# A change to a kernel

A Trainium2 kernel in raw Bass. Each change is traced through the code before it is run; then its result is given, and at the end why.

## The inputs

From the reference program:

~~~python
kernel_name = 'mk_decoder_preln_d2_seqx_r8_5e5c4a'
~~~

The reference program's inputs, by name, type and shape:

~~~text
x: float32 [4, 256, 256]
ctx_512: float32 [4, 256, 64]
L0_attn_q_w: float32 [2048, 256]
L0_attn_q_b: float32 [2048]
L0_attn_k_w: float32 [2048, 256]
L0_attn_k_b: float32 [2048]
L0_attn_v_w: float32 [2048, 256]
L0_attn_v_b: float32 [2048]
L0_attn_a_w: float32 [16, 256]
L0_attn_a_b: float32 [16]
L0_attn_b_w: float32 [16, 256]
L0_attn_b_b: float32 [16]
L0_attn_og_w: float32 [2048, 256]
L0_attn_o_w: float32 [256, 2048]
L0_attn_o_b: float32 [256]
L0_xattn_W_k: float32 [64, 64]
L0_xattn_b_k: float32 [64]
L0_xattn_ln_gamma: float32 [256]
L0_xattn_ln_beta: float32 [256]
L0_ffn_U: float32 [8, 256, 64]
L0_ffn_V: float32 [8, 64, 256]
L0_ffn_W1: float32 [256, 256]
L0_ffn_b1: float32 [256]
L0_ffn_W2: float32 [256, 8]
L0_ffn_b2: float32 [8]
L1_attn_Wqkv_w: float32 [768, 256]
L1_attn_Wqkv_b: float32 [768]
L1_attn_out_w: float32 [256, 256]
L1_attn_out_b: float32 [256]
L1_xattn_Wq: float32 [2048, 256]
L1_xattn_w_kc_q: float32 [16, 128, 192]
L1_xattn_w_kc_kv: float32 [16, 128, 64]
L1_xattn_W_qr: float32 [16, 192, 64]
L1_xattn_W_kr: float32 [16, 64, 64]
L1_xattn_Wo: float32 [256, 2048]
L1_ffn_w_gate: float32 [256, 8]
L1_ffn_w_gate_up: float32 [8, 256, 256]
L1_ffn_w_down: float32 [8, 128, 256]
L1_ffn_w_sh_gate_up: float32 [256, 1024]
L1_ffn_w_sh_down: float32 [512, 256]
~~~

## The kernel

This version passes the check below. Parts that the changes do not touch are left out, as marked.

~~~python
from contextlib import ExitStack, contextmanager
import concourse.bass as bass
from concourse import mybir
F32 = mybir.dt.float32
F32R = mybir.dt.float32r
ALU = mybir.AluOpType
ACT = mybir.ActivationFunctionType
AX_X = mybir.AxisListType.X
ds = bass.ds
P = 128
B, S, D = 4, 256, 256
T = B * S
NT = T // P
KT = D // P
TB = S // P
LN_EPS = 1e-5
H0, D0, CHUNK = 16, 128, 64
NORM_FLOOR = (1e-12 ** 2) * D0
XC = 64
# ... lines 20 to 39 left out
SF = SH6 // P
# ... lines 41 to 59 left out
        self.eng, self.sem, self.n, self.loop = eng, sem, 0, None
# ... lines 61 to 93 left out
        "b_w": tiles(g["L0_attn_b_w"].T),
# ... lines 95 to 124 left out
def constants(np):
# ... lines 126 to 131 left out
    sin_k, cos_k = tables(S, XC)
# ... lines 133 to 152 left out
def decoder(nc, a, out):
    with ExitStack() as kept:
# ... lines 155 to 158 left out
        def sem(name):
            return kept.enter_context(nc.semaphore(name))
        bank = [kept.enter_context(nc.psum_tensor(f"bank{n}", [P, 512], F32)) for n in range(8)]
        X = sb("X", [P, NT, D])
        HN = sb("HN", [P, NT, D])
        HT = sb("HT", [P, KT, T])
        ident = sb("ident", [P, P])
# ... lines 166 to 180 left out
        big = sb("big", [P, 16384])
# ... lines 182 to 185 left out
        work = sb("work", [P, 9216])
# ... lines 187 to 189 left out
        o_w = sb("o_w", [P, H0, D])
# ... lines 191 to 194 left out
        b_w = sb("b_w", [P, KT, H0])
        bb_row = sb("bb_row", [P, H0])
        ob_row = sb("ob_row", [P, D])
        mask = sb("mask", [P, P])
# ... lines 199 to 202 left out
        outT = big[:, :].rearrange("p (h t) -> p h t", h=H0)
        bt = big[:, (H0 - 1) * T:(H0 - 1) * T + 6 * NT * H0].rearrange("p (n c) -> p n c", n=6)
        qkT = work[:, 0:2 * T].rearrange("p (n t) -> p n t", n=2)
        qk_tok = [work[:, 2 * T:3 * T].rearrange("p (t c) -> p t c", t=4), HN[:, 0:NT // 2, :]]
        attn = work[:, 3 * T:4 * T].rearrange("p (t i) -> p t i", t=NT)
        v_tok = work[:, 4 * T:6 * T].rearrange("p (j t d) -> p j t d", j=2, t=NT)
# ... lines 209 to 233 stand in the diff
        x_e = work[:, 1024:2048].rearrange("p (n t j) -> p n t j", n=2, t=TB)
        x_oT = work[0:XC, 2048:2560].rearrange("p (n i) -> p n i", n=2)
        x_stat = sb("x_stat", [P, TB, 6])
# ... lines 237 to 286 left out
        AB = bank[1][:, :].rearrange("p (m t) -> p m t", m=KT)
# ... lines 288 to 297 left out
        LQ = bank[0:2]
# ... lines 299 to 316 left out
        EY = [bank[n][:, :].rearrange("p (t d) -> p t d", t=TB) for n in (3, 6)]
        ES = bank[4:6]
        EL = bank[2][:, 0:NT * E6].rearrange("p (t e) -> p t e", t=NT)
        with ExitStack() as early:
            H_hi, H_lo = passing(early, "H_hi", [P, KT, T], F32R), passing(early, "H_lo", [P, KT, T], F32R)
# ... lines 322 to 352 left out
            return of_shared[:, u, :] if u < SF else of_experts[:, u - SF, :]
        ld_x = [sem(f"ld_x{b}") for b in range(B)]
        ld_c = sem("ld_c")
        ld_1 = sem("ld_1")
        ld_w = sem("ld_w")
        ld_b = [sem(f"ld_b{j}") for j in range(2)]
        h_hi = sem("h_hi")
        h_lo = sem("h_lo")
        w_hi = sem("w_hi")
        w_lo = sem("w_lo")
# ... lines 363 to 367 left out
        ln_h = sem("ln_h")
        ln_tr = sem("ln_tr")
        ln_ht = sem("ln_ht")
        x_bias = sem("x_bias")
        bt_mm = sem("bt_mm")
        bt_abs = sem("bt_abs")
# ... lines 374 to 379 left out
        gate_ok = sem("gate_ok")
# ... lines 381 to 390 left out
        pv_mm = sem("pv_mm")
        outT_ok = sem("outT_ok")
# ... lines 393 to 398 stand in the diff
        ld_g = sem("ld_g")
        ld_p = sem("ld_p")
# ... lines 401 to 404 left out
        kvt_mm = sem("kvt_mm")
        kvt_ok = sem("kvt_ok")
        kvn_mm = sem("kvn_mm")
        kvn_ok = sem("kvn_ok")
        lat_ok = sem("lat_ok")
        lat_mm = sem("lat_mm")
        latT_ok = sem("latT_ok")
# ... lines 412 to 499 left out
        def _(sp):
            for b in range(B):
# ... lines 502 to 521 stand in the diff
                    sp.wait_ge(w_lo, 2 * i + j)
# ... lines 523 to 528 stand in the diff
            for dst, src in ((f_w1[:], "f_w1"), (f_b1[:], "f_b1"), (f_w2[:], "f_w2"), (f_sel[:], "f_sel"), (f_v, "f_v"), (f_u, "f_u")):
                sp.dma_start(dst, a[src]).then_inc(ld_3, 16)
            sp.dma_start(f_b2[:, :], a["f_b2"].partition_broadcast(P)).then_inc(ld_3, 16)
            for dst, src in ((a_w, "a_w"), (a_b, "a_b"), (a_par, "a_par"), (a_ow, "a_ow"), (e_gate, "e_gate")):
                sp.dma_start(dst[:], a[src]).then_inc(ld_4, 16)
            for dst, src in ((aob_row, "aob"), (e_rev, "e_rev")):
                sp.dma_start(dst[:, :], a[src].partition_broadcast(P)).then_inc(ld_4, 16)
# ... lines 536 to 539 left out
            for dst, src in ((qr_T, "qr_T"), (kr_T, "kr_T")):
                sp.dma_start(dst, a[src]).then_inc(ld_g, 16)
            sp.dma_start(wq, a["wq"]).then_inc(ld_a, 16)
            for dst, src in ((kc_kv, "kc_kv"), (wo_T, "wo_T")):
                sp.dma_start(dst, a[src]).then_inc(ld_p, 16)
# ... lines 545 to 552 left out
            for b in range(B):
                sp.wait_ge(ey_ok, E6 * b + E6)
                sp.dma_start(ov[:, TB * b:TB * b + TB, :], X[:, TB * b:TB * b + TB, :]).then_inc(s_out, 16)
            sp.wait_ge(s_out, 16 * B)
        @block.gpsimd
        def _(pool):
            nc.gpsimd.memset(half[:, :], -0.5).then_inc(consts, 1)
            pool.wait_ge(consts, 1)
            def ln_power(s, b, place=None):
                at = TB * b if place is None else place
                pool.wait_ge(ln_ve, ln_before(s, b) + 1)
                nc.gpsimd.tensor_tensor(ln_r[:, at:at + TB], ln_var[:, at:at + TB], half[:, 0:TB],
                                        ALU.pow).then_inc(ln_pw, 1)
            def weights_lo(h, j, src):
# ... lines 567 to 596 stand in the diff
            def similarity_power(b):
                pool.wait_ge(xs_ve, b + 1)
                nc.gpsimd.tensor_tensor(x_v[:, 1, :], x_v[:, 0, :], half[:, 0:TB], ALU.pow).then_inc(xs_pw, 1)
            ln_power(1, 0)
            ln_power(1, 1)
            similarity_power(0)
            ln_power(2, 0)
            similarity_power(1)
            ln_power(1, 2)
            ln_power(2, 1)
# ... lines 607 to 616 left out
            nc.gpsimd.memset(work[:, 2560:4672], 0.0).then_inc(consts, 1)
            pool.wait_ge(ln_h, 4 * B)
            pool.wait_ge(ld_4, 16 * 7)
            nc.gpsimd.tensor_tensor(X[:, :, :], X[:, :, :], aob_row[:, :].unsqueeze(1).broadcast_to([P, NT, D]),
                                    ALU.add).then_inc(x_bias, 1)
            def normalise(K):
                pool.wait_ge(as_rc, K + 1)
                for n in (2 * K, 2 * K + 1):
                    nc.gpsimd.tensor_tensor(a_p[:, n % 6], a_p[:, n % 6],
                                            a_rc[:, n % 6, :].unsqueeze(2).broadcast_to([P, TB, S]), ALU.mult).then_inc(ap_ok, 1)
            def latent_input_lo(b):
                pool.wait_ge(xh_ok, b + 1)
                pool.wait_ge(ln_ht, ln_before(4, b) + 1)
                cols = slice(b * S, b * S + S)
                nc.gpsimd.tensor_tensor(x_lo[:, :, cols], HT[:, :, cols], x_hi[:, :, cols].bitcast(F32), ALU.subtract).then_inc(xl_ok, 1)
            def fused_lo(p, k):
                pool.wait_ge(ah_ok, KT * p + k + 1)
                nc.gpsimd.tensor_tensor(A_lo[:, p % 2, k, :], A[:, p, k, :], A_hi[:, p % 2, k, :].bitcast(F32), ALU.subtract).then_inc(al_ok, 1)
# ... lines 635 to 643 left out
            def rotated(n):
# ... lines 645 to 648 left out
                nc.gpsimd.tensor_tensor(l_rot[:, 2, :], l_pr[:, 4, :], l_pr[:, 5, :], ALU.add).then_inc(lb_add, 1)
# ... lines 650 to 655 left out
            def layer_norm_lo(b):
                pool.wait_ge(e_hi, b + 1)
                cols = slice(b * S, b * S + S)
                nc.gpsimd.tensor_tensor(E_lo[:, :, cols], HT[:, :, cols], E_hi[:, :, cols].bitcast(F32), ALU.subtract).then_inc(e_lo, 1)
# ... lines 660 to 665 left out
            def shared_down_lo(n):
                pool.wait_ge(ds_hi, 1)
                nc.gpsimd.tensor_tensor(shared_lo[:, n], e_sdn[:, n], shared_hi[:, n].bitcast(F32), ALU.subtract).then_inc(ds_lo, 1)
            latent_input_lo(B - 2)
            pool.wait_ge(lat_r, 1)
            nc.gpsimd.tensor_tensor(lat_lo[:, :], latT[:, :], lat_hi[:, :].bitcast(F32), ALU.subtract).then_inc(lat_r, 1)
# ... lines 672 to 690 left out
            pool.wait_ge(ln_h, ln_before(5, 1) + 1)
# ... lines 692 to 698 left out
            pool.wait_ge(ln_h, ln_before(5, 3) + 1)
# ... lines 700 to 702 left out
        def _(v):
            link = Chain(v, dve)
            def ln_stats(s, b, place=None):
                at = TB * b if place is None else place
                two = slice(at, at + TB)
                for i in range(TB):
                    ins = nc.vector.bn_stats(ln_stat[:, at + i, :], X[:, ds(TB * b + i, 1), :].rearrange("p o c -> p (o c)"))
                link(ins)
                if place is not None:
                    nc.vector.memset(ln_none[:, :], 0.0)
                for i in range(TB):
                    ins = nc.vector.bn_aggr(ln_mv[:, at + i, :], ln_stat[:, at + i, :])
                link(ins)
                nc.vector.tensor_scalar(ln_var[:, two], ln_mv[:, two, 1], LN_EPS, None, ALU.add).then_inc(ln_ve, 1)
            def ln_apply(s, b, place=None):
                at = TB * b if place is None else place
                two = slice(at, at + TB)
                v.wait_ge(ln_pw, ln_before(s, b) + 1)
                link(nc.vector.scalar_tensor_tensor(out=ln_t[:, two], in0=ln_r[:, two], scalar=-0.5, in1=ln_r[:, two],
                                                    op0=ALU.mult, op1=ALU.mult))
                link(nc.vector.tensor_tensor(ln_t[:, two], ln_t[:, two], ln_var[:, two], ALU.mult))
                link(nc.vector.scalar_tensor_tensor(out=ln_rstd[:, two], in0=ln_t[:, two], scalar=1.5, in1=ln_r[:, two],
                                                    op0=ALU.add, op1=ALU.mult))
                for i in range(TB):
                    ins = nc.vector.tensor_scalar(HN[:, at + i:at + i + 1, :], X[:, ds(TB * b + i, 1), :],
                                                  ln_mv[:, at + i, 0:1], ln_rstd[:, at + i:at + i + 1],
                                                  ALU.subtract, ALU.mult)
                ins.then_inc(ln_h, 1)
# ... lines 731 to 755 stand in the diff
                                        ALU.max).then_inc(ss_read, 1)
            def scale_of(g, j, a):
# ... lines 758 to 761 left out
                link(nc.vector.scalar_tensor_tensor(out=norm_r[:, j, a, :], in0=norm[:, 2, a, :], scalar=1.5,
                                                    in1=norm[:, 1, a, :], op0=ALU.add, op1=ALU.mult))
                nc.vector.tensor_tensor(qk_tok[a][:, :, 0:D0], qk_tok[a][:, :, 0:D0],
                                        norm_r[:, j, a, 0:4].unsqueeze(2).broadcast_to([P, 4, D0]), ALU.mult).then_inc(qs_ok, 1)
# ... lines 766 to 775 left out
            def take_gate(h, j, n):
                v.wait_ge(tanh_done, 2 * h + n + 1)
                half_head = gate[:, j, 512 * n:512 * n + 512]
                nc.vector.scalar_tensor_tensor(out=half_head, in0=half_head, scalar=1.0, in1=GT[n], op0=ALU.add,
                                               op1=ALU.mult).then_inc(gate_ok, 1)
# ... lines 781 to 785 left out
            def take_tile(h, j, t, after, bias_after):
                if t == 0:
                    v.wait_ge(ld_b[j], 16 * bias_after + 16)
# ... lines 789 to 791 left out
                nc.vector.tensor_tensor(qk_tok[t // 4][:, t % 4, :], PJ[t % 3][:, 0:2 * D0], qkv_b[:, j, 0:2 * D0],
                                        ALU.add).then_inc(qkv_ok, 1)
                nc.vector.tensor_tensor(v_tok[:, j, t, :], PJ[t % 3][:, 2 * D0:3 * D0], qkv_b[:, j, 2 * D0:3 * D0],
                                        ALU.add).then_inc(pj_read, 1)
# ... lines 796 to 813 stand in the diff
                if after:
                    for n in range(2):
                        gate_out(h - 1, 1 - j, n)
                else:
                    take_gate(h, j, 1)
# ... lines 819 to 826 stand in the diff
            nc.vector.tensor_tensor(c, z, m, ALU.max).then_inc(bt_abs, 1)
            v.wait_ge(bt_abs, 1)
            v.wait_ge(bt_exp, 1)
            nc.vector.tensor_scalar(w, u, 1.0, None, ALU.add).then_inc(bt_w, 1)
            v.wait_ge(bt_w, 1)
            link(nc.vector.tensor_scalar(c, w, -1.0, None, ALU.add))
            link(nc.vector.tensor_tensor(c, u, c, ALU.subtract))
# ... lines 834 to 838 left out
            link(nc.vector.tensor_tensor(beta[:, :, :].rearrange("p t h -> p (t h)"), c, lw, ALU.add))
# ... lines 840 to 844 left out
            weigh_keys(H0 - 1, 1)
            for n in range(2):
# ... lines 847 to 852 stand in the diff
                if b >= 2:
                    v.wait_ge(xs_exp, b - 1)
# ... lines 855 to 860 left out
                nc.vector.tensor_scalar(x_v[:, 0, :], x_mv[:, :, 1], X0_EPS, None, ALU.add).then_inc(xs_ve, 1)
# ... lines 862 to 887 left out
            def mixture(b):
# ... lines 889 to 893 left out
                nc.vector.tensor_tensor(lg, lg, f_st[:, 0, :].unsqueeze(2).broadcast_to(wide), ALU.subtract).then_inc(fl_ex, 1)
# ... lines 895 to 897 left out
                nc.vector.tensor_tensor(al, ex, f_st[:, 2, :].unsqueeze(2).broadcast_to(wide), ALU.mult).then_inc(fl_al, 1)
# ... lines 899 to 904 left out
            def add_mixture(b):
                v.wait_ge(fo_mm, b + 1)
                nc.vector.tensor_tensor(X[:, TB * b:TB * b + TB, :], X[:, TB * b:TB * b + TB, :], FO, ALU.add).then_inc(fo_read, 1)
                v.wait_ge(fo_read, b + 1)
            def add_out(t):
                v.wait_ge(o_mm, t + 1)
                nc.vector.tensor_tensor(X[:, t, :], X[:, t, :], bank[t % 2][:, 0:D], ALU.add).then_inc(o_read, 1)
# ... lines 912 to 915 left out
            v.wait_ge(x_bias, 1)
# ... lines 917 to 965 left out
            def value_rows(b):
                v.wait_ge(av_tr, b + 1)
                for n in range(TB * KT):
                    src = bank[1][:, n * P:n * P + P].rearrange("p (g o c) -> p o g c", g=4, o=2)
# ... lines 970 to 972 left out
            def attend_rows(K):
                b, k = divmod(K, PAIRS)
                for n in (2 * K, 2 * K + 1):
# ... lines 976 to 978 left out
                    if 1 <= K <= ALL and n == 2 * K:
                        two = slice((2 * K - 2) % 6, (2 * K - 2) % 6 + 2)
# ... lines 981 to 992 left out
            def attend_self(b):
                v.wait_ge(ao_mm, b + 1)
                xb = X[:, ds(TB * b, TB), :]
                src = AB if b < B - 1 else AB_last
# ... lines 997 to 1012 left out
            def rope_mixed(n):
                i = TILES * n + 2
                v.wait_ge(lb_mm, i + 1)
                src = LQ[i % 2][:, :].rearrange("p (b s) -> p b s", b=2)
# ... lines 1017 to 1033 left out
            def row_scale(s):
                two = slice(2 * s % 4, 2 * s % 4 + 2)
# ... lines 1036 to 1087 left out
            def route_logits():
                v.wait_ge(er_mm, B)
                link(nc.vector.tensor_reduce(mx, EL, AX_X, ALU.max))
                nc.vector.tensor_tensor(lg, EL, mx.unsqueeze(2).broadcast_to(wide), ALU.subtract).then_inc(er_sub, 1)
# ... lines 1092 to 1108 left out
            def down_weights_lo(n):
                v.wait_ge(d_hi, n + 1)
                nc.vector.tensor_tensor(down_lo[:, 4 * n:4 * n + 4], e_dn[:, 4 * n:4 * n + 4],
                                        down_hi[:, 4 * n:4 * n + 4].bitcast(F32), ALU.subtract).then_inc(d_lo, 1)
            def gated_lo(U, n):
                v.wait_ge(ea_hi, U + 1)
                nc.vector.tensor_tensor(act_lo[:, n % 3], e_act[:, n % 2], act_hi[:, n % 3].bitcast(F32),
                                        ALU.subtract).then_inc(ea_lo, 1)
# ... lines 1117 to 1180 left out
        @block.scalar
        def _(act):
            def ln_columns(s, b, src):
                act.wait_ge(ln_tr, ln_before(s, b) + 1)
                nc.scalar.copy(HT[:, :, ds(S * b, S)], src[:, :].rearrange("p (k t) -> p k t", k=KT)).then_inc(ln_ht, 1)
            def weights_hi(h, j, after, src=w_new):
                act.wait_ge(ld_w, 16 * h + 16)
# ... lines 1188 to 1205 stand in the diff
                act.wait_ge(qkv_ok, NT * h + t + 1)
                for n in range(2):
                    ins = nc.scalar.activation(sq_out[:, n, :], qk_tok[t // 4][:, t % 4, n * D0:n * D0 + D0], ACT.Square,
                                               accum_out=sumsq[:, j, t // 4, n, t % 4:t % 4 + 1])
                ins.then_inc(sq_ok, 1)
            def columns(h, n):
                act.wait_ge(tq_mm, 4 * h + n + 1)
                nc.scalar.copy(qkT[:, :, n * S:n * S + S], TQ).then_inc(tq_ok, 1)
            def gate_tanh(h, j, n):
                act.wait_ge(gate_mm, 2 * h + n + 1)
                nc.scalar.activation(gate[:, j, 512 * n:512 * n + 512], GT[n], ACT.Tanh, scale=0.5).then_inc(tanh_done, 1)
            def head_columns(h, j, after, more):
                for t in range(NT):
# ... lines 1219 to 1242 stand in the diff
            act.wait_ge(bt_w, 1)
            nc.scalar.activation(lw, w, ACT.Ln).then_inc(bt_ln, 1)
            head_columns(1, 1, 1, True)
            with nc.scalar.Fori(1, H0 // 2 - 1) as i:
                for j in range(2):
                    head_columns(2 * i + j, j, 2, True)
            head_columns(H0 - 2, 0, 2, True)
# ... lines 1250 to 1255 stand in the diff
            def context_exp(b):
                n = b % 2
                act.wait_ge(xs_nm, b + 1)
                for t in range(TB):
                    ins = nc.scalar.activation(x_e[:, n, t, :], x_sim[:, n, t, :], ACT.Exp, bias=x_nm[:, n, t:t + 1],
# ... lines 1261 to 1267 left out
            def ranks(b, n):
                act.wait_ge(fx_mm, 2 * b + n + 1)
                nc.scalar.copy(f_vx[:, 2 * n:2 * n + 2, :], FX[n]).then_inc(fx_ok, 1)
# ... lines 1271 to 1273 left out
            def mixture_columns(b):
                act.wait_ge(fa_tr, b + 1)
                nc.scalar.copy(f_aT, FT).then_inc(fa_T, 1)
# ... lines 1277 to 1341 left out
            def next_columns(b, kind):
# ... lines 1343 to 1347 left out
                elif kind == 1:
                    for o in range(2):
                        for m in range(KT):
                            ins = nc.scalar.activation(a_k[b % 2][:, o, m, :], AB[:, m, :], ACT.Identity,
                                                       bias=a_bs[:, 2 + 2 * o + m:3 + 2 * o + m], scale=a_par[:, o:o + 1])
# ... lines 1353 to 1360 left out
            def context_columns(b, m):
                act.wait_ge(ac_mm, KT * b + m + 1)
                nc.scalar.copy(a_cT[:, m, :], AC[:, m, :]).then_inc(ac_T, 1)
            def attend_exps(K):
                b, k = divmod(K, PAIRS)
                if 2 <= K <= ALL + 1:
                    act.wait_ge(at_mm, 2 * (K - 2) + 1)
                    nc.scalar.copy(a_pT[:, 2 * ((K - 2) % 4)], AT[0]).then_inc(at_ev, 1)
                for n in (2 * K, 2 * K + 1):
                    if K < ALL:
                        act.wait_ge(as_nm, n + 1)
                        for t in range(TB):
                            ins = nc.scalar.activation(a_p[:, n % 6, t, :], AS[n % 4][:, t, :], ACT.Exp,
                                                       bias=a_nm[:, n % 6, t:t + 1], accum_out=a_sum[:, n % 6, t:t + 1])
# ... lines 1375 to 1385 left out
            def latent_columns(b, src):
                act.wait_ge(ln_tr, ln_before(4, b) + 1)
                nc.scalar.copy(x_hi[:, :, S * b:S * b + S], src[:, :].rearrange("p (k t) -> p k t", k=KT)).then_inc(xh_ok, 1)
                nc.scalar.copy(HT[:, :, S * b:S * b + S], src[:, :].rearrange("p (k t) -> p k t", k=KT)).then_inc(ln_ht, 1)
            def fused_hi(p, k):
                if p >= 2:
                    act.wait_ge(lb_mm, TILES * last_use(p - 2) + TILES)
                nc.scalar.copy(A_hi[:, p % 2, k, :], A[:, p, k, :]).then_inc(ah_ok, 1)
# ... lines 1394 to 1396 left out
            def query_hi(n):
                act.wait_ge(lu_mm, n + 1)
                for j in range(2):
                    at = slice(XC * j, XC * j + XC)
                    nc.scalar.copy(l_u[at, n % 2, j, :], LU[at, :]).then_inc(lu_hi, 1)
# ... lines 1402 to 1409 left out
            def turned(s, j):
                act.wait_ge(lt_mm, 2 * s + j + 1)
                nc.scalar.copy(l_pT[:, j], LT[j]).then_inc(lt_ok, 1)
            def attended(s):
                p, b = step(s)
                act.wait_ge(lv_mm, s + 1)
                nc.scalar.copy(l_cT[:, p, b * S:b * S + S], LC[:, s % 2, :]).then_inc(lc_ok, 1)
            def layer_norm_hi(b):
                ln_columns(5, b, LNB[b])
                act.wait_ge(ln_ht, ln_before(5, b) + 1)
                nc.scalar.copy(E_hi[:, :, b * S:b * S + S], HT[:, :, b * S:b * S + S]).then_inc(e_hi, 1)
            def unit_hi(u):
                nc.scalar.copy(unit_part(u, UE_hi, US_hi), unit_weights(u)).then_inc(u_hi, 1)
            nc.scalar.copy(lat_hi[:, :], latT[:, :]).then_inc(lat_r, 1)
            latent_columns(B - 1, bank[3])
            query_hi(0)
            for s in range(STEPS + 2):
# ... lines 1427 to 1440 left out
                if s == 6:
                    act.wait_ge(ld_s, 16)
                    nc.scalar.copy(shared_hi[:, :, :], e_sdn[:, :, :]).then_inc(ds_hi, 1)
# ... lines 1444 to 1456 left out
            def down_weights_hi(n):
                nc.scalar.copy(down_hi[:, 4 * n:4 * n + 4], e_dn[:, 4 * n:4 * n + 4]).then_inc(d_hi, 1)
            def gated_hi(U, n, after):
# ... lines 1460 to 1462 left out
                nc.scalar.copy(act_hi[:, n % 3], e_act[:, n % 2]).then_inc(ea_hi, 1)
# ... lines 1464 to 1487 left out
        def _(pe):
            mm = nc.tensor.matmul
            def ln_turn(s, b, dst, place=None, behind=1):
                if s or b >= 2:
                    pe.wait_ge(ln_ht, ln_before(s, b) - behind)
                pe.wait_ge(ln_h, ln_before(s, b) + 1)
                for t in range(TB):
                    for k in range(KT):
                        ins = nc.tensor.transpose(dst[:, k * S + t * P:k * S + t * P + P],
                                                  HN[:, (TB * b if place is None else place) + t, k * P:k * P + P],
# ... lines 1498 to 1515 stand in the diff
                if not after and t % TB == 0:
                    pe.wait_ge(h_lo, t // TB + 1)
                if t >= 3 or after:
                    pe.wait_ge(pj_read, NT * h + (t - 3 if t >= 3 else (-2, -1, -3)[t]) + 1)
                cols = slice(t * P, t * P + P)
                for k in range(KT):
                    for m, (x_part, w_part) in enumerate(((H_hi, W_hi), (H_hi, W_lo), (H_lo, W_hi))):
                        ins = mm(PJ[t % 3][:, 0:3 * D0], x_part[:, k, cols], w_part[:, j, k, 0:3 * D0],
                                 start=(k == 0 and m == 0), stop=(k == KT - 1 and m == 2))
# ... lines 1525 to 1535 stand in the diff
                                 start=(k == 0 and m == 0), stop=(k == KT - 1 and m == 2))
                ins.then_inc(gate_mm, 1)
            def turn_queries(h, n, after):
# ... lines 1539 to 1541 left out
                for c in range(2):
                    for t in range(2):
                        ins = nc.tensor.transpose(TQ[:, c, t * P:t * P + P],
                                                  qk_tok[n // 2][:, 2 * (n % 2) + t, c * D0:c * D0 + D0], ident[:, :])
# ... lines 1546 to 1556 stand in the diff
                    ins.then_inc(sc_mm, 1)
            def values(g, j, n, last):
                if last:
                    pe.wait_ge(outT_ok, 2 * g - 2 + n + 1)
                else:
                    pe.wait_ge(gate_ok, 2 * g + 2 + n + 1)
                pe.wait_ge(masked, 2 * g + n + 1)
                for t in range(4 * n, 4 * n + 4):
                    ins = mm(OV[n][:, t % 4, :], v_tok[:, j, t, :], attn[:, t, :], start=True, stop=True)
                ins.then_inc(pv_mm, 1)
# ... lines 1567 to 1576 stand in the diff
                        scores(h - 1, after > 1)
                    if t == 6:
                        turn_queries(h, 0, after)
# ... lines 1580 to 1600 stand in the diff
                    head(2 * i + j, j, 2)
            def context_product(b):
                pe.wait_ge(ln_ht, ln_before(1, b) + 1)
                for k in range(KT):
                    ins = mm(XO[0:XC, 0:S], kv[:, TB * b + k, :], HT[:, k, b * S:b * S + S],
# ... lines 1606 to 1625 left out
            def ffn_hidden(b):
                pe.wait_ge(ln_ht, ln_before(2, b) + 1)
# ... lines 1628 to 1705 left out
            def project(b, kind):
                if kind:
                    pe.wait_ge(a_ok, 3 * b + kind)
                elif not b:
                    pe.wait_ge(ln_ht, ln_before(3, 0) + 1)
                else:
                    pe.wait_ge(av_ok, b)
                    pe.wait_ge(ln_ht, 4 * B + max(0, b - 2))
# ... lines 1714 to 1740 left out
            out_heads(1, H0 // 2, last_head)
            pe.wait_ge(outT_ok, 2 * H0)
# ... lines 1743 to 1748 stand in the diff
            context_product(0)
            out_tile(3, 1)
            context_similarity(0)
# ... lines 1752 to 1950 left out
            def expert_up(b, u, after):
# ... lines 1952 to 1958 left out
                for gu in range(2):
                    for k in range(KT):
                        w_hi, w_lo = unit_part(u, UE_hi, US_hi), unit_part(u, UE_lo, US_lo)
# ... lines 1962 to 2020 left out
            def expert_down(b, u, after):
# ... lines 2022 to 2031 left out
                for t in range(TB):
                    dst = ES[t][:, 0:D] if u < SF else EY[(u - SF) % 2][:, t, :]
# ... lines 2034 to 2070 left out
~~~

## The check

Each version is built for the chip and then run in the instruction-level simulator with its race detector on. The run must end, and the outputs must be finite and agree with the reference within bounds. A version can fail by a data race, a semaphore race, a deadlock, NaN or inf, wrong values, a read of memory that it has not written, or a refusal by the build. The simulator fills memory that was never written with NaN and refuses most reads of bytes that still belong to an earlier tile.

## Change 1, to the kernel above

~~~diff
--- before.py
+++ after.py
@@ -209,25 +209,25 @@
         gate = work[:, 6 * T:8 * T].rearrange("p (j t) -> p j t", j=2)
         qkv_b = work[:, 8 * T + 256:9 * T].rearrange("p (j c) -> p j c", j=2)
         w_new = HN[:, NT // 2:NT, :].rearrange("p t d -> p (t d)")
-        w_first = o_w[:, 0:KT * 4 * D0 // D, :].rearrange("p h d -> p (h d)")
+        w_first, w_second = [o_w[:, 4 * n:4 * n + 4, :].rearrange("p h d -> p (h d)") for n in range(2)]
         sq_out = sb("sq_out", [P, 2, D0])
         PJ = bank[0:3]
         TQ = bank[3][:, :].rearrange("p (n t) -> p n t", n=2)
         SC = [b[:, :].rearrange("p (t i) -> p t i", t=4) for b in bank[4:6]]
         OV = [b[:, :].rearrange("p (t d) -> p t d", t=4) for b in bank[6:8]]
         GT = [b[:, :] for b in bank[6:8]]
-        PRB = bank[6][:, 0:NT * H0]
-        ctx_tok = work[:, 3 * T:3 * T + NT * XC].rearrange("p (t c) -> p t c", t=NT)
-        ctxT = work[0:XC, 2 * T:3 * T]
+        PRB = bank[4][:, 0:NT * H0]
+        ctx_tok = HN[:, NT // 2:NT // 2 + 2, :].rearrange("p t (n c) -> p (t n) c", c=XC)
+        ctxT = big[0:XC, 8 * T:9 * T]
         wk_T = sb("wk_T", [XC, XC])
         bk_col = sb("bk_col", [XC, 1])
         bk_row = sb("bk_row", [P, XC])
         kvT = sb("kvT", [XC, T])
         kv = sb("kv", [P, NT, XC])
-        cos_k = work[:, 0:2 * XC].rearrange("p (t c) -> p t c", t=TB)
-        sin_k = work[:, 2 * XC:4 * XC].rearrange("p (t c) -> p t c", t=TB)
-        rot_k = work[:, 4 * XC:4 * XC + NT * XC].rearrange("p (t c) -> p t c", t=NT)
-        lat2 = work[:, 5 * T:6 * T].rearrange("p (t c) -> p t c", t=NT)
+        cos_k = HN[:, NT - 2, 0:2 * XC].rearrange("p (t c) -> p t c", t=TB)
+        sin_k = HN[:, NT - 2, 2 * XC:4 * XC].rearrange("p (t c) -> p t c", t=TB)
+        rot_k = work[:, 0:NT * XC].rearrange("p (t c) -> p t c", t=NT)
+        lat2 = work[:, 3 * T:4 * T].rearrange("p (t c) -> p t c", t=NT)
         lat = sb("lat", [P, NT, XC])
         latT = sb("latT", [P, T])
         x_sim = work[:, 0:1024].rearrange("p (n t j) -> p n t j", n=2, t=TB)
@@ -393,6 +393,7 @@
         o_mm = sem("o_mm")
         o_read = sem("o_read")
         ld_cx = sem("ld_cx")
+        ld_k = sem("ld_k")
         ld_2 = sem("ld_2")
         ld_3 = sem("ld_3")
         ld_4 = sem("ld_4")
@@ -502,20 +503,19 @@
                 sp.dma_start(X[:, TB * b:TB * b + TB, :], xv[:, TB * b:TB * b + TB, :]).then_inc(ld_x[b], 16)
                 if b == 0:
                     sp.dma_start(ident[:, :], a["ident"]).then_inc(ld_c, 16)
-            sp.dma_start(w_first, a["w_head"][0]).then_inc(ld_w, 16)
-            for dst, src in ((ctxT, "ctxT"), (wk_T[:, :], "wk_T"), (bk_col[:, :], "bk"), (ctx_tok, "ctx"),
-                             (cos_k, "cos_k"), (sin_k, "sin_k")):
+                if b == 1:
+                    sp.dma_start(w_first, a["w_head"][0]).then_inc(ld_w, 16)
+            sp.dma_start(qkv_b[:, 0], a["qkv_b"][0].partition_broadcast(P)).then_inc(ld_b[0], 16)
+            sp.dma_start(b_w[:], a["b_w"]).then_inc(ld_1, 16)
+            sp.dma_start(bb_row[:, :], a["bb"].partition_broadcast(P)).then_inc(ld_1, 16)
+            sp.dma_start(w_second, a["w_head"][1]).then_inc(ld_w, 16)
+            for dst, src in ((ctxT, "ctxT"), (wk_T[:, :], "wk_T"), (bk_col[:, :], "bk")):
                 sp.dma_start(dst, a[src]).then_inc(ld_cx, 16)
             sp.dma_start(bk_row[:, :], a["bk"].rearrange("c o -> (c o)").partition_broadcast(P)).then_inc(ld_cx, 16)
-            for dst, src in ((b_w, "b_w"), (mask, "mask")):
-                sp.dma_start(dst[:], a[src]).then_inc(ld_1, 16)
-            for dst, src in ((bb_row, "bb"), (ob_row, "ob")):
-                sp.dma_start(dst[:, :], a[src].partition_broadcast(P)).then_inc(ld_1, 16)
-            for j in range(2):
-                sp.dma_start(qkv_b[:, j], a["qkv_b"][j].partition_broadcast(P)).then_inc(ld_b[j], 16)
-            sp.wait_ge(ln_tr, B)
-            sp.dma_start(w_new, a["w_head"][1]).then_inc(ld_w, 16)
-            sp.wait_ge(w_lo, 1)
+            sp.dma_start(mask[:, :], a["mask"]).then_inc(ld_1, 16)
+            sp.dma_start(qkv_b[:, 1], a["qkv_b"][1].partition_broadcast(P)).then_inc(ld_b[1], 16)
+            sp.dma_start(ob_row[:, :], a["ob"].partition_broadcast(P)).then_inc(ld_1, 16)
+            sp.wait_ge(w_lo, 2)
             sp.dma_start(o_w[:], a["o_w"]).then_inc(ld_o, 16)
             with nc.sync.Fori(1, H0 // 2) as i:
                 for j in range(2):
@@ -523,6 +523,9 @@
                     sp.dma_start(w_new, a["w_head"][2 * i + j]).then_inc(ld_w, 16)
                     sp.wait_ge(pj_read, 2 * NT * i - NT + NT * j)
                     sp.dma_start(qkv_b[:, j], a["qkv_b"][2 * i + j].partition_broadcast(P)).then_inc(ld_b[j], 16)
+            sp.wait_ge(w_lo, H0)
+            for dst, src in ((ctx_tok, "ctx"), (cos_k, "cos_k"), (sin_k, "sin_k")):
+                sp.dma_start(dst, a[src]).then_inc(ld_k, 16)
             sp.wait_ge(pj_mm, NT * H0)
             for dst, src in ((gam_row, "gam"), (bet_row, "bet")):
                 sp.dma_start(dst[:, :], a[src].partition_broadcast(P)).then_inc(ld_2, 16)
@@ -567,30 +570,30 @@
                 pool.wait_ge(w_hi, h + 1)
                 nc.gpsimd.tensor_tensor(W_lo[:, j].rearrange("p k c -> p (k c)"), src,
                                         W_hi[:, j].bitcast(F32).rearrange("p k c -> p (k c)"), ALU.subtract).then_inc(w_lo, 1)
-            for b in range(B):
-                ln_power(0, b)
-                if b == 2:
-                    weights_lo(0, 0, w_first)
-            for b in range(B):
-                pool.wait_ge(h_hi, b + 1)
-                nc.gpsimd.tensor_tensor(H_lo[:, :, b * S:b * S + S], HT[:, :, b * S:b * S + S],
-                                        H_hi[:, :, b * S:b * S + S].bitcast(F32), ALU.subtract).then_inc(h_lo, 1)
-            pool.wait_ge(ln_h, B)
-            pool.wait_ge(ld_1, 16 * 4)
-            nc.gpsimd.tensor_tensor(X[:, :, :], X[:, :, :], ob_row[:, :].unsqueeze(1).broadcast_to([P, NT, D]),
-                                    ALU.add).then_inc(x_bias, 1)
+            ln_power(0, 0)
+            ln_power(0, 1)
+            weights_lo(0, 0, w_first)
+            ln_power(0, 2)
+            ln_power(0, 3)
+            def add_bias(t):
+                return nc.gpsimd.tensor_tensor(X[:, ds(t, 1), :].rearrange("p o d -> p (o d)"),
+                                               X[:, ds(t, 1), :].rearrange("p o d -> p (o d)"), ob_row[:, :], ALU.add)
             def norm_power(h, a):
                 pool.wait_ge(ss_read, 2 * h + a + 1)
                 nc.gpsimd.tensor_tensor(norm[:, 1, a, :], norm[:, 0, a, :], half[:, 0:NT], ALU.pow).then_inc(ss_pow, 1)
             norm_power(0, 0)
             pool.wait_ge(qs_ok, 1)
-            weights_lo(1, 1, w_new)
+            weights_lo(1, 1, w_second)
+            pool.wait_ge(ln_h, B)
+            pool.wait_ge(ld_1, 16 * 4)
             with nc.gpsimd.Fori(0, H0 // 2 - 1) as i:
                 for j in range(2):
                     norm_power(2 * i + j, 1)
                     norm_power(2 * i + j + 1, 0)
                     pool.wait_ge(qs_ok, 4 * i + 2 * j + 3)
                     weights_lo(2 * i + j + 2, j, w_new)
+                add_bias(i)
+            add_bias(NT - 1).then_inc(x_bias, 1)
             norm_power(H0 - 2, 1)
             norm_power(H0 - 1, 0)
             norm_power(H0 - 1, 1)
@@ -731,25 +734,23 @@
             def ln_rows(s, b, place=None):
                 ln_stats(s, b, place)
                 ln_apply(s, b, place)
-            for b in range(B):
+            def input_stats(b):
                 v.wait_ge(ld_x[b], 16)
-                ln_rows(0, b)
-            v.wait_ge(ld_cx, 16 * 7)
-            v.wait_ge(kvn_mm, 1)
-            nc.vector.tensor_tensor(kv[:, :, :], bank[3][:, :].rearrange("p (t c) -> p t c", t=NT),
-                                    bk_row[:, :].unsqueeze(1).broadcast_to([P, NT, XC]), ALU.add).then_inc(kvn_ok, 1)
-            hf = XC // 2
-            for b in range(B):
-                two = slice(TB * b, TB * b + TB)
-                nc.vector.tensor_tensor(rot_k[:, two, 0:hf], ctx_tok[:, two, hf:XC], sin_k[:, :, 0:hf], ALU.mult)
-                nc.vector.tensor_tensor(rot_k[:, two, hf:XC], ctx_tok[:, two, 0:hf], sin_k[:, :, hf:XC], ALU.mult)
-                ins = nc.vector.tensor_tensor(lat[:, two, :], ctx_tok[:, two, :], cos_k, ALU.mult)
-            link(ins)
-            link(nc.vector.tensor_tensor(lat[:, :, :], lat[:, :, :], rot_k, ALU.add))
-            for j in range(2):
-                ins = nc.vector.tensor_copy(lat2[:, :, j * XC:j * XC + XC], lat[:, :, :])
-            ins.then_inc(lat_ok, 1)
-            v.wait_ge(ld_1, 16 * 4)
+                ln_stats(0, b)
+            def input_lo(b):
+                v.wait_ge(h_hi, b + 1)
+                cols = slice(b * S, b * S + S)
+                nc.vector.tensor_tensor(H_lo[:, :, cols], bank[6 + b % 2][:, :].rearrange("p (k t) -> p k t", k=KT),
+                                        H_hi[:, :, cols].bitcast(F32), ALU.subtract).then_inc(h_lo, 1)
+            input_stats(0)
+            input_stats(1)
+            ln_apply(0, 0)
+            ln_apply(0, 1)
+            input_stats(2)
+            input_lo(0)
+            input_lo(1)
+            input_stats(3)
+            ln_apply(0, 2)
             def norms_of(g, j, a):
                 v.wait_ge(sq_ok, NT * g + 4 * a + 4)
                 nc.vector.tensor_scalar(norm[:, 0, a, :], sumsq[:, j, a].rearrange("p n t -> p (n t)"), NORM_FLOOR, None,
@@ -796,18 +797,27 @@
             def head_rows(h, j, after, pairs):
                 for t in range(NT):
                     take_tile(h, j, t, after, pairs)
+                    if not after and t == 1:
+                        input_lo(2)
+                        ln_apply(0, 3)
+                    if not after and t == 4:
+                        input_lo(3)
                     if after and t == 1:
                         scale_of(h - 1, 1 - j, 1)
                         weigh_keys(h - 1, 1 - j)
                         take_gate(h, j, 0)
                     if t == 3:
                         norms_of(h, j, 0)
-                        if not after:
-                            take_gate(h, j, 0)
                     if t == 4:
                         if after:
                             take_gate(h, j, 1)
                         scale_of(h, j, 0)
+                        if after == 1:
+                            v.wait_ge(kvn_mm, 1)
+                            nc.vector.tensor_tensor(kv[:, :, :], bank[5][:, :].rearrange("p (t c) -> p t c", t=NT),
+                                                    bk_row[:, :].unsqueeze(1).broadcast_to([P, NT, XC]), ALU.add).then_inc(kvn_ok, 1)
+                    if not after and t == 5:
+                        take_gate(h, j, 0)
                     if after and t == 5:
                         for n in range(2):
                             mask_scores(h - 1, 1 - j, n)
@@ -819,8 +829,8 @@
                 norms_of(h, j, 1)
             head_rows(0, 0, 0, 0)
             z, m, u, w, lw, c = [bt[:, n, :] for n in range(6)]
+            v.wait_ge(ld_1, 16 * 4)
             v.wait_ge(bt_mm, 1)
-            v.wait_ge(ld_1, 16 * 4)
             link(nc.vector.tensor_tensor(z.rearrange("p (t h) -> p t h", t=NT), PRB.rearrange("p (t h) -> p t h", t=NT),
                                          bb_row[:, :].unsqueeze(1).broadcast_to([P, NT, H0]), ALU.add))
             link(nc.vector.tensor_scalar(m, z, -1.0, None, ALU.mult))
@@ -847,6 +857,17 @@
                 mask_scores(H0 - 1, 1, n)
             for n in range(2):
                 gate_out(H0 - 1, 1, n)
+            v.wait_ge(ld_k, 16 * 3)
+            hf = XC // 2
+            ctx_b, lat_b, rot_b = [w.rearrange("p (b t) c -> p b t c", b=B) for w in (ctx_tok, lat[:, :, :], rot_k)]
+            sin_b, cos_b = [w.unsqueeze(1) for w in (sin_k, cos_k)]
+            nc.vector.tensor_tensor(rot_b[:, :, :, 0:hf], ctx_b[:, :, :, hf:XC], sin_b[:, :, :, 0:hf].broadcast_to([P, B, TB, hf]), ALU.mult)
+            nc.vector.tensor_tensor(rot_b[:, :, :, hf:XC], ctx_b[:, :, :, 0:hf], sin_b[:, :, :, hf:XC].broadcast_to([P, B, TB, hf]), ALU.mult)
+            link(nc.vector.tensor_tensor(lat_b, ctx_b, cos_b.broadcast_to([P, B, TB, XC]), ALU.mult))
+            link(nc.vector.tensor_tensor(lat[:, :, :], lat[:, :, :], rot_k, ALU.add))
+            for j in range(2):
+                ins = nc.vector.tensor_copy(lat2[:, :, j * XC:j * XC + XC], lat[:, :, :])
+            ins.then_inc(lat_ok, 1)
             def similarity(b):
                 n = b % 2
                 v.wait_ge(xs_mm, b + 1)
@@ -1188,18 +1209,23 @@
                 if after:
                     act.wait_ge(pj_mm, NT * h - NT)
                 nc.scalar.copy(W_hi[:, j].rearrange("p k c -> p (k c)"), src).then_inc(w_hi, 1)
-            for b in range(B):
-                if b == 1:
-                    weights_hi(0, 0, False, w_first)
-                if b == 2:
-                    act.wait_ge(ld_cx, 16 * 7)
-                    for n in range(2):
-                        act.wait_ge(kvt_mm, n + 1)
-                        nc.scalar.activation(kvT[:, 512 * n:512 * n + 512], bank[n][0:XC, :], ACT.Identity,
-                                             bias=bk_col[:, :]).then_inc(kvt_ok, 1)
+            def input_hi(b):
+                act.wait_ge(ln_tr, b + 1)
+                nc.scalar.copy(H_hi[:, :, b * S:b * S + S], bank[6 + b % 2][:, :].rearrange("p (k t) -> p k t", k=KT)).then_inc(h_hi, 1)
+            def input_columns(b):
+                act.wait_ge(h_lo, b + 1)
                 ln_columns(0, b, bank[6 + b % 2])
-                act.wait_ge(ln_ht, b + 1)
-                nc.scalar.copy(H_hi[:, :, b * S:b * S + S], HT[:, :, b * S:b * S + S]).then_inc(h_hi, 1)
+            def context_columns_T(n):
+                act.wait_ge(ld_cx, 16 * 4)
+                act.wait_ge(kvt_mm, n + 1)
+                nc.scalar.activation(kvT[:, 512 * n:512 * n + 512], bank[5 - n][0:XC, :], ACT.Identity,
+                                     bias=bk_col[:, :]).then_inc(kvt_ok, 1)
+            weights_hi(0, 0, False, w_first)
+            input_hi(0)
+            input_hi(1)
+            input_columns(0)
+            input_columns(1)
+            input_hi(2)
             def squares(h, j, t, after):
                 if after or t:
                     act.wait_ge(sq_ok, NT * h + t)
@@ -1219,24 +1245,27 @@
                     if t == 6:
                         columns(h, 0)
                     squares(h, j, t, after)
+                    if not after and t == 1:
+                        input_columns(2)
+                    if not after and t == 3:
+                        input_hi(3)
+                    if not after and t == 4:
+                        input_columns(3)
+                        gate_tanh(h, j, 0)
+                    if after == 1 and t < 2:
+                        context_columns_T(t)
                     if after and t == 1:
                         gate_tanh(h, j, 0)
-                    if t == 3:
-                        if after:
-                            columns(h - 1, 2)
-                            gate_tanh(h, j, 1)
-                            columns(h - 1, 3)
-                        else:
-                            gate_tanh(h, j, 0)
+                    if after and t == 3:
+                        columns(h - 1, 2)
+                        gate_tanh(h, j, 1)
+                        columns(h - 1, 3)
                     if more and t == 4:
-                        weights_hi(h + 1, 1 - j, after)
+                        weights_hi(h + 1, 1 - j, after, w_new if after else w_second)
                 if not after:
                     gate_tanh(h, j, 1)
                 columns(h, 1)
             head_columns(0, 0, 0, True)
-            for n in range(2):
-                act.wait_ge(lat_mm, n + 1)
-                nc.scalar.copy(latT[:, 512 * n:512 * n + 512], bank[4 + n][:, :]).then_inc(latT_ok, 1)
             z, m, u, w, lw, c = [bt[:, n, :] for n in range(6)]
             act.wait_ge(bt_abs, 1)
             nc.scalar.activation(u, c, ACT.Exp, scale=-1.0).then_inc(bt_exp, 1)
@@ -1250,6 +1279,11 @@
             head_columns(H0 - 1, 1, 2, False)
             for n in (2, 3):
                 columns(H0 - 1, n)
+            def latent_turned(n):
+                act.wait_ge(lat_mm, n + 1)
+                nc.scalar.copy(latT[:, 512 * n:512 * n + 512], bank[2 + n][:, :]).then_inc(latT_ok, 1)
+            for n in range(2):
+                latent_turned(n)
             def context_out(b):
                 act.wait_ge(xo_mm, b + 1)
                 nc.scalar.activation(x_oT[:, b % 2, :], XO[0:XC, 0:S], ACT.Copy, scale=X0_SCALE).then_inc(xo_ok, 1)
@@ -1498,18 +1532,28 @@
                                                   ident[:, :])
                 ins.then_inc(ln_tr, 1)
             pe.wait_ge(ld_c, 16)
-            for b in range(B):
-                ln_turn(0, b, bank[6 + b % 2])
-                if b == 1:
-                    pe.wait_ge(ld_cx, 16 * 7)
-                    for n in range(2):
-                        mm(bank[n][0:XC, :], wk_T[:, :], ctxT[:, 512 * n:512 * n + 512], start=True, stop=True).then_inc(kvt_mm, 1)
-                    for t in range(NT):
-                        ins = mm(bank[3][:, t * XC:t * XC + XC], ctxT[:, t * P:t * P + P], wk_T[:, :], start=True, stop=True)
-                    ins.then_inc(kvn_mm, 1)
-            pe.wait_ge(kvt_ok, 2)
-            pe.wait_ge(kvn_ok, 1)
-            pe.wait_ge(ln_ht, B)
+            ln_turn(0, 0, bank[6])
+            ln_turn(0, 1, bank[7])
+            def beta_product(b):
+                if b == 0:
+                    pe.wait_ge(ld_1, 16 * 4)
+                pe.wait_ge(ln_ht, b + 1)
+                for t in range(TB * b, TB * b + TB):
+                    for k in range(KT):
+                        ins = mm(PRB[:, t * H0:t * H0 + H0], HT[:, k, t * P:t * P + P], b_w[:, k, :],
+                                 start=(k == 0), stop=(k == KT - 1))
+                if b == B - 1:
+                    ins.then_inc(bt_mm, 1)
+            def context_keys(n):
+                pe.wait_ge(ld_cx, 16 * 4)
+                if n:
+                    pe.wait_ge(bt_abs, 1)
+                mm(bank[5 - n][0:XC, :], wk_T[:, :], ctxT[:, 512 * n:512 * n + 512], start=True, stop=True).then_inc(kvt_mm, 1)
+            def context_values():
+                pe.wait_ge(kvt_ok, 1)
+                for t in range(NT):
+                    ins = mm(bank[5][:, t * XC:t * XC + XC], ctxT[:, t * P:t * P + P], wk_T[:, :], start=True, stop=True)
+                ins.then_inc(kvn_mm, 1)
             def project_tile(h, j, t, after):
                 if t == 0:
                     pe.wait_ge(w_lo, h + 1)
@@ -1525,11 +1569,9 @@
                 ins.then_inc(pj_mm, 1)
             def project_gate(h, j, n, after):
                 if not after:
-                    pe.wait_ge(h_lo, 2 * n + 2)
+                    pe.wait_ge(ln_ht, n + 3)
                 elif after > 1:
                     pe.wait_ge(outT_ok, 2 * h - 4 + n + 1)
-                else:
-                    pe.wait_ge(bt_abs, 1)
                 for k in range(KT):
                     for m, (x_part, w_part) in enumerate(((H_hi, W_hi), (H_lo, W_hi), (H_hi, W_lo))):
                         ins = mm(GT[n], w_part[:, j, k, 3 * D0:4 * D0], x_part[:, k, 512 * n:512 * n + 512],
@@ -1546,11 +1588,11 @@
                 ins.then_inc(tq_mm, 1)
             def scores(g, after):
                 pe.wait_ge(tq_ok, 4 * g + 4)
-                if not after:
-                    pe.wait_ge(latT_ok, 2)
                 for n in range(2):
                     if after:
                         pe.wait_ge(masked, 2 * g + n - 1)
+                    else:
+                        pe.wait_ge((kvt_ok, kvn_ok)[n], 2 - n)
                     for t in range(4 * n, 4 * n + 4):
                         ins = mm(SC[n][:, t % 4, :], qkT[:, 1, t * P:t * P + P], qkT[:, 0, t * P:t * P + P],
                                  start=True, stop=True)
@@ -1567,10 +1609,20 @@
             def head(h, j, after):
                 for t in range(NT):
                     project_tile(h, j, t, after)
+                    if not after and t == 1:
+                        ln_turn(0, 2, bank[6])
+                    if not after and t == 4:
+                        ln_turn(0, 3, bank[7])
+                    if not after and t == 5:
+                        project_gate(h, j, 0, after)
+                    if not after and t in (3, 4, 5, 7):
+                        beta_product((3, 4, 5, 7).index(t))
                     if after and t in (1, 3):
                         project_gate(h, j, t // 2, after)
-                    if not after and t in (3, 7):
-                        project_gate(h, j, t // 4, after)
+                    if after == 1 and t in (0, 1):
+                        context_keys(t)
+                    if after == 1 and t == 3:
+                        context_values()
                     if after and t in (3, 4):
                         turn_queries(h - 1, t - 1, after)
                     if after and t == 5:
@@ -1580,21 +1632,11 @@
                 if after:
                     for n in range(2):
                         values(h - 1, 1 - j, n, False)
+                else:
+                    project_gate(h, j, 1, after)
                 turn_queries(h, 1, after)
             pe.wait_ge(consts, 1)
             head(0, 0, 0)
-            pe.wait_ge(lat_ok, 1)
-            for t in range(NT):
-                ins = nc.tensor.transpose(bank[4 + t // 4][:, t % 4 * P:t % 4 * P + P], lat2[:, t, :], ident[:, :])
-                if t % 4 == 3:
-                    ins.then_inc(lat_mm, 1)
-            pe.wait_ge(ld_1, 16 * 4)
-            pe.wait_ge(gate_ok, 1)
-            for t in range(NT):
-                for k in range(KT):
-                    ins = mm(PRB[:, t * H0:t * H0 + H0], HT[:, k, t * P:t * P + P], b_w[:, k, :],
-                             start=(k == 0), stop=(k == KT - 1))
-            ins.then_inc(bt_mm, 1)
             head(1, 1, 1)
             with nc.tensor.Fori(1, H0 // 2) as i:
                 for j in range(2):
@@ -1743,6 +1785,11 @@
             for t in range(2):
                 out_heads(t, last_head, H0)
             out_tile(2, 0)
+            pe.wait_ge(lat_ok, 1)
+            for t in range(NT):
+                ins = nc.tensor.transpose(bank[2 + t // 4][:, t % 4 * P:t % 4 * P + P], lat2[:, t, :], ident[:, :])
+                if t % 4 == 3:
+                    ins.then_inc(lat_mm, 1)
             out_tile(2, 1)
             turn(1, 0)
             out_tile(3, 0)
~~~

### Trace

1. Hunks in order.
   - Views: `w_first, w_second` are `o_w` rows 0-3 and 4-7. `PRB` moves to bank 4, `ctx_tok`/`cos_k`/`sin_k` to `HN` rows 4-6, `ctxT` to `big` 8T:9T, `rot_k` to `work` 0:512, `lat2` to `work` 3T:4T.
   - New semaphore `ld_k`.
   - SP: reordered loads. Both head-weight loads are on `ld_w`, `ld_cx` has 4 loads, `ld_1` has 4, `ld_k` has 3, and the wait before `o_w` is now `w_lo` 2.
   - Pool: H_lo is removed, and the bias add is spread through the loop as `add_bias`.
   - DVE: `input_stats`, `input_lo`, the kv add inside head 1, and the context rotation moved after the last head.
   - ACT: `input_hi`, `input_columns`, `context_columns_T`, `latent_turned`.
   - PE: input turns, beta product, context keys and values inside heads 0 and 1, and the latent transposes after `out_tile(2, 0)` into banks 2 and 3.

2. Counts. `ld_1`: b_w, bb_row, mask and ob_row give 64, and every wait printed is `16 * 4`. `ld_cx`: ctxT, wk_T, bk_col and bk_row give 64, waited as `16 * 4`. `ld_k`: three loads, waited as `16 * 3`. `ld_b[0]` and `ld_b[1]` get one load each before the loop. These agree, because each shared one is waited at its full total.

3. `ld_w` is different, since its waits name partial totals. Writers on SP: `sp.dma_start(w_first, a["w_head"][0]).then_inc(ld_w, 16)` inside the load loop at b == 1. Later comes `sp.dma_start(w_second, a["w_head"][1]).then_inc(ld_w, 16)`. Between them SP issues the X loads of b = 2 and 3, qkv_b[0], b_w and bb_row, with no `sp.wait_ge` in the printed lines.
   Reader on ACT: `act.wait_ge(ld_w, 16 * h + 16)`, which is 16 for `weights_hi(0, 0, False, w_first)` and 32 for head 1.

4. Question: can the wait for 16 be met by the second load's increments? Both loads can be in flight before ACT's first wait is met. The Trainium skill's DMA page states that DMAs of one issuing engine do not complete in FIFO order, and that two in-flight DMAs on one semaphore can fill each other's count. For instance, part of w_second's sixteen together with part of w_first's sixteen makes 16. ACT would then copy `w_first` into `W_hi[:, 0]` before all its bytes have landed. Nothing printed makes SP wait for the consumer of the first 16 before issuing the second.

5. Was the removed code ordered? It had `sp.wait_ge(ln_tr, B)` before the second load. PE's turn of b = 3 waits `ln_ht` 2. That increment came from ACT's `ln_columns(0, 1)`, which stood behind `weights_hi(0, ...)` and so behind the wait for 16. Only one load was outstanding at that wait. The diff deletes this wait. In the steady loop, line 522 `sp.wait_ge(w_lo, 2 * i + j)` still orders each further load behind the consumer of an earlier one. The unordered pair is therefore heads 0 and 1 only, and the question in step 4 stays open as a fault.

6. Head 0 deadlock check.
   - PE turns b = 0 and 1 after `ln_h` 1 and 2. ACT's `input_hi(0)` and `input_hi(1)` follow `ln_tr`, DVE's `input_lo` follows `h_hi`, and `input_columns` follows `h_lo`.
   - After tile 1, PE's turn of b = 2 needs `ln_ht` 1 and `ln_h` 3. `ln_apply(0, 2)` stands before `head_rows`.
   - Tile 4 needs `h_lo` 3, which `input_lo(2)` gives after DVE's tile 1.
   - The turn of b = 3 needs `ln_h` 4, from `ln_apply(0, 3)`, also after tile 1, and `ln_ht` 2.
   - ACT's `input_hi(3)` stands after `squares` of tile 3. DVE's `norms_of` at t = 3 needs exactly that `sq_ok`, so no cycle forms.
   - `gate_tanh` at t = 4 needs `gate_mm` 1, issued after PE's tile 5, and tile 5 needs `pj_read` 3, already past. It drains.

7. Banks 6 and 7. `project_gate(0, 0, 0)` overwrites bank 6 after `ln_ht` 3, the third ACT copy out of it, which itself followed DVE's `h_lo` 3. `project_gate(0, 0, 1)` takes `ln_ht` 4 for bank 7. Both reads are covered.

8. Banks 4 and 5 in head 1. `context_keys(0)` writes bank 5. `context_keys(1)` writes bank 4 after `bt_abs` 1, which DVE raises after its PRB read. `context_values` rewrites bank 5 after `kvt_ok` 1. Scores of head 0 wait `kvt_ok` 2 for bank 4 and `kvn_ok` 1 for bank 5. All are ordered.

9. Reused SBUF. `HN` rows 4-7 are overwritten by head 2's weights after `w_lo` 2. That follows ACT's `weights_hi(1)` at t = 4, which stands behind `input_hi(3)` and its `ln_tr` 4, so the turns have read them. `o_w` overwrites both `w_first` and `w_second` after `w_lo` 2. The context loads land in `HN` rows 4-6 after `w_lo` H0 = 16, the last subtraction from `w_new`.

10. Tail. DVE writes `rot_k` and `lat2` after `gate_out(15)`. That follows the last values product, so `qkT` and `attn` are finished with. PE's latent transposes into banks 2 and 3 follow `lat_ok`, after ACT's last `columns` read of bank 3. The next users of banks 2 and 3 are in lines left out.

11. Bias. `add_bias(i)` runs for i = 0..6 and then for 7, which covers the eight tiles. It starts after `ln_h` 4, when the normalising reads of X are complete. `ob_row` is loaded under `ld_1` 64.

12. Weighing. Everything followed closes except `ld_w`. That pair is unordered on every schedule, since no line stands between the second load's increments and the first wait for 16. Stale weights are only the possible consequence of a bad interleaving. The race detector is expected to report the ambiguous wait itself, ahead of any wrong value, so a semaphore race on `ld_w` is the forecast.

Verdict before the run: it fails with a semaphore race (chance of passing: 10 in 100).

### Result

The version failed with a semaphore race.

~~~text
SemaphoreRace: Activation (I-2944) waits for semaphore $106 ld_w >= 16, which can be met by SP (I-55) (incremented it to 16) and also by SP (I-61) (incremented it to 32): on hardware the wait may pass after either.
~~~

## Trying a fix

Steps 3 to 5 found it: Activation (I-2944) waits for 16 on `ld_w`, while SP (I-55) loads `w_first` and SP (I-61) loads `w_second`. The second load must be issued after that wait; `w_hi` 1, raised by the copy behind it, proves this.

~~~diff
--- before.py
+++ after.py
@@ -509,4 +509,5 @@
             sp.dma_start(b_w[:], a["b_w"]).then_inc(ld_1, 16)
             sp.dma_start(bb_row[:, :], a["bb"].partition_broadcast(P)).then_inc(ld_1, 16)
+            sp.wait_ge(w_hi, 1)
             sp.dma_start(w_second, a["w_head"][1]).then_inc(ld_w, 16)
             for dst, src in ((ctxT, "ctxT"), (wk_T[:, :], "wk_T"), (bk_col[:, :], "bk")):
~~~

The second load's increments now come after the wait for 16. No cycle is added: `weights_hi(0, 0, False, w_first)` needs only the first load, which SP issues earlier. `w_hi` rises only on ACT, and its second increment needs `w_second`. All totals on `ld_w` stay, and `w_lo` orders the later loads. The remaining risk is a fault in the moved context work that the first report hid, likely around banks 2 and 3 in left-out lines. Chance of passing: 84 in 100.

The patched version passed the check.

The pass confirms that the added wait removes the race. The patched version was not run on a chip. The cause says the second load "must be issued after that wait", which is stricter than the rule. It would also do for SP itself to wait for 16 on `ld_w` before it issues the second load, since the second load's increments would then come after those that ACT's wait counts. A separate semaphore with shifted counts would also do. The patch gives up the two loads' overlap and holds back the seven loads after `w_second`, which need no such order. The forecast's risk around banks 2 and 3 was a guess at left-out lines.

## Why change 1 failed

The rule comes from the message and the Trainium skill's DMA page: two DMAs in flight on one semaphore can fill each other's count, seen on trn2 as stale data. Before the change, `sp.wait_ge(ln_tr, B)` protected the second load through ACT's earlier wait. A chip could copy part of `w_first` into `W_hi` before it lands; not run.

The trace in hindsight. Steps 3 to 5 decided it and hold: the diff prints every SP line between the two loads, and none of them is a wait. Step 10 rested on left-out lines for the next users of banks 2 and 3, and said so. The patched version adds one SP wait and leaves the compute code of steps 6 to 11 as it was, so its pass supports those closings in the simulator.

Step 7 has one false detail: it calls the copy behind `ln_ht` 3 "the third ACT copy out of it". ACT copies bank 6 in `input_hi(0)`, `input_columns(0)`, `input_hi(2)` and `input_columns(2)`, so it is the fourth copy out of bank 6 and the third increment of `ln_ht`. The ordering that step 7 concludes still holds.

To carry over. When a change deletes a wait between two DMA loads that increment one semaphore, check whether any wait for a partial total can now be met while both are in flight, and trace what the deleted wait had ordered. The later load is safe when its increments are ordered after that wait, or after the increments that the wait counts.
